# A change to a kernel

A Trainium2 kernel in raw Bass. Each change is traced through the code before it is run; then its result is given, and at the end why.

## The inputs

From the reference program:

~~~python
kernel_name = 'mk_metaformer_d1_conv_nchw256_r4_d8863b'
~~~

The reference program's inputs, by name, type and shape:

~~~text
x: float32 [16, 64, 56, 56]
L0_conv_weight: float32 [64, 64, 3, 3]
L0_conv_bias: float32 [64]
L0_ffn_W_gat: float32 [64, 16]
L0_ffn_att_src: float32 [4, 4]
L0_ffn_att_dst: float32 [4, 4]
L0_ffn_b_gat: float32 [16]
L0_ffn_ln_gamma: float32 [16]
L0_ffn_ln_beta: float32 [16]
L0_ffn_W1: float32 [4, 64, 128]
L0_ffn_b1: float32 [4, 128]
L0_ffn_W2: float32 [4, 128, 64]
L0_ffn_b2: float32 [4, 64]
L0_ffn_edge_index: int32 [2, 262144]
~~~

## The kernel

This version passes the check below. Parts that the changes do not touch are left out, as marked.

~~~python
# ... lines 1 to 4 stand in the diff
BF16 = mybir.dt.bfloat16
F16 = mybir.dt.float16
I32 = mybir.dt.int32
U32 = mybir.dt.uint32
U16 = mybir.dt.uint16
ALU = mybir.AluOpType
ACT = mybir.ActivationFunctionType
AX = mybir.AxisListType
P = 128
B, CH, HGT, WID = 16, 64, 56, 56
HALF_ROWS = HGT // 2
HALF = HALF_ROWS * WID
CHUNKS = 4
CHUNK = HALF // CHUNKS
CHUNK_ROWS = HALF_ROWS // CHUNKS
TAPS = 9
M = B * HGT * WID
TOK = 112
TOK_TILES = HALF // TOK
PARTS = 2
PART_CHUNKS = CHUNKS // PARTS
PTOK = 98
PTOK_TILES = HALF // PARTS // PTOK
UNITS = B * PARTS
assert PTOK_TILES * PTOK * PARTS == HALF and CHUNK % PTOK == 0
GROUP = 36
FLAT = B * CH * HGT * WID
# ... lines 32 to 36 left out
QUAD = P // CHUNKS
# ... lines 38 to 43 left out
HEADS, DIM = 4, 4
FEAT = HEADS * DIM
ROW = FEAT + 2 * HEADS
VALS = FEAT + HEADS
BLK = 1024
BLK_BITS, LO_BITS = 10, 7
HI = BLK // P
NB = M // BLK
NQ = M // P
SORT_TILES = 64
SG = ECOLS // SORT_TILES
STEP = 32
LINE = 4
# ... lines 57 to 59 left out
FIELDS = 2
# ... lines 61 to 64 left out
SLOT_COLS = RUN_COLS * RUN
U = 2
# ... lines 67 to 71 left out
G = UG * U
BUFS = 4
UNROLL = 4
# ... lines 75 to 82 left out
TWIN = 64
RANK_STEPS = 2 * NB
RANK_COLS = ECOLS // 2
PSUM_COLS = 512
assert NB <= TWIN and P == 2 * TWIN
EXPERTS, HID = 4, 128
GQ = 7
GATE_BUFS = 8
PAIR_COUNT = B // 2
SLICES = ((0, 1), (1, 2), (2, 4), (4, 6), (6, 8))
PAIR_Q = 2 * HGT * WID // P
PAIR_TURNS = PAIR_Q // GQ
SLICE_Q = max(z - a for a, z in SLICES) * PAIR_Q
assert PAIR_TURNS * GQ == PAIR_Q and PAIR_COUNT * PAIR_Q == NQ
# ... lines 97 to 110 left out
def rolled(eng, start, stop, sig, per_trip):
    first = sig.value
    with eng.Fori(start, stop) as i:
        sig.base, sig.k = (i - start) * per_trip + first, 0
        yield i
        assert sig.k == per_trip, sig.k
    sig.base, sig.k = first + (stop - start) * per_trip, 0
def build(nc, x, conv_w, conv_b, w_gat, att_src, att_dst, b_gat, ln_g, ln_b, w1, b1, w2, b2, edges, out):
    ctx = ExitStack()
    with ctx:
        def sb(name, shape, dt=F32):
            return ctx.enter_context(nc.sbuf_tensor(name, shape, dt))
        def sems(names):
            return {n: ctx.enter_context(nc.semaphore(n)) for n in names.split()}
# ... lines 125 to 128 left out
        x1_d = dram("x1_d", [B * CHUNKS, P, CHUNK])
        t_d = dram("t_d", [B * CHUNKS, P, CHUNK])
        mlp_d = dram("mlp_d", [B * CHUNKS, P, EXPERTS, CHUNK])
# ... lines 132 to 135 left out
        gate_d = dram("gate_d", [NQ // GQ, GQ, 3 * EXPERTS, P], BF16)
        ident = sb("ident", [P, P])
        ident_h = sb("ident_h", [P, P], BF16)
# ... lines 139 to 158 left out
        pick = sb("pick", [2 * 3 * EXPERTS, EXPERTS, P], BF16)
# ... lines 160 to 162 left out
        A = ctx.enter_context(nc.psum_tensor("A", [P, 4, 512], F32))
        C = ctx.enter_context(nc.psum_tensor("C", [P, 4, 512], F32))
        with ExitStack() as ph:
            def tb(name, shape, dt=F32):
                return ph.enter_context(nc.sbuf_tensor(name, shape, dt))
# ... lines 168 to 173 left out
            X, D = [], []
            for t, edge_t in ((X, src), (D, dst)):
                t.append(tb(f"pixels{len(X)}{len(D)}", [P, CHUNKS, CHUNK])[:])
                t.append(edge_t[:].bitcast(F32)[:, 0:HALF].rearrange("p (c n) -> p c n", c=CHUNKS))
            S = tb("S", [P, CHUNKS, CHUNK])
            Q = [tb(f"Q{k}", [P, HALF_ROWS + 2, WID + 2], BF16) for k in range(2)]
            std2 = tb("std2", [P, CHUNK])
            dev = tb("dev", [TOK, TOK_TILES, 2])
            rstd = tb("rstd", [TOK, TOK_TILES, 2])
            rows = tb("rows", [TOK, TOK_TILES, 2 * ROW])
# ... lines 184 to 250 left out
            def _(sp):
# ... lines 252 to 312 left out
                def store_rows(b):
                    hold(sp, s["rows_ready"], b + 1, s["sp_turns"])
                    for h in range(2):
                        sp.dma_start(node_img[b, h], rows[:, :, h * ROW:(h + 1) * ROW]).then_inc(s["rows_stored"], 16)
                def store_pair(i, more):
                    for k in range(2):
                        b = i * 2 + k
                        hold(sp, s["summed"], b + 1, s["sp_turns"])
                        sp.dma_start(x1_d[bass.ds(b * CHUNKS, CHUNKS)].rearrange("c p n -> p c n"), X[k]).then_inc(s[f"x1_stored{k}"], 16)
# ... lines 322 to 324 left out
                        sp.dma_start(t_d[bass.ds(b * CHUNKS, CHUNKS)].rearrange("c p n -> p c n"), D[k]).then_inc(s[f"t_stored{k}"], 16)
# ... lines 326 to 341 left out
            def _(pool):
# ... lines 343 to 387 left out
                for h in range(2):
                    mine = pick[:, :, h * CH:(h + 1) * CH]
# ... lines 390 to 409 left out
            def part_mean(pe, u):
# ... lines 411 to 414 left out
                for c in range(cs.start, cs.stop):
                    mm = pe.matmul(A[:, c, 0:CHUNK], halves[:], X[k][:, c, :], start=True, stop=True)
                mm.then_inc(s["mean_ready"], 1)
            def part_variance(pe, u):
                b, k, cs, part = part_of(u)
                pe.wait_ge(s["squared"], u + 1)
                squares = S[:, cs].rearrange("p c n -> p (c n)")
                for j in range(PTOK_TILES):
                    mm = pe.matmul(A[0:PTOK, cs.start, CHUNK + j * 2:CHUNK + (j + 1) * 2], squares[:, j * PTOK:(j + 1) * PTOK],
                                   halves[:].rearrange("p (h c) -> p h c", h=2)[:, :, 0], start=True, stop=True)
                mm.then_inc(s["var_ready"], 1)
            def part_spread(pe, u):
# ... lines 427 to 429 left out
                for j in range(PTOK_TILES):
                    for h in range(2):
                        mm = pe.matmul(A[h * CH:(h + 1) * CH, cs.start + j // per, (j % per) * PTOK:(j % per + 1) * PTOK],
                                       rstd1[:, part, j, h:h + 1].broadcast_to([PTOK, CH]), ident[0:PTOK, 0:PTOK], start=True, stop=True)
                mm.then_inc(s["rstd_spread"], 1)
            def rank_cols(q):
                return [slice((q % 2) * RANK_COLS + c * PSUM_COLS, (q % 2) * RANK_COLS + (c + 1) * PSUM_COLS) for c in range(RANK_COLS // PSUM_COLS)]
            def rank_step(pe, q):
# ... lines 438 to 443 left out
                for c, cols in enumerate(rank_cols(q)):
                    mm = pe.matmul(C[:, (q % 2) * 2 + c, :], twin_h[:, b:b + 1].broadcast_to([P, P]), base_h[:, cols], start=False, stop=True)
                mm.then_inc(s["rank_ready"], 1)
            def mean_of(pe, src_t, done):
                for c in range(CHUNKS):
                    mm = pe.matmul(A[:, c, 0:CHUNK], halves[:], src_t[:, c, :], start=True, stop=True)
                mm.then_inc(done, 1)
            VAR_AT = 512 - 2 * TOK_TILES
            def variance_of(pe, k, done):
                squares = S[:].rearrange("p c n -> p (c n)")
                for j in range(TOK_TILES):
                    mm = pe.matmul(C[0:TOK, k, VAR_AT + j * 2:VAR_AT + (j + 1) * 2], squares[:, j * TOK:(j + 1) * TOK],
                                   halves[:].rearrange("p (h c) -> p h c", h=2)[:, :, 0], start=True, stop=True)
                mm.then_inc(done, 1)
            def spread_rstd(pe, out_ps, done):
                for j in range(TOK_TILES):
                    for h in range(2):
                        mm = pe.matmul(out_ps[h * CH:(h + 1) * CH, j // 4, (j % 4) * TOK:(j % 4 + 1) * TOK],
# ... lines 462 to 464 left out
            def _(pe):
                pe.wait_ge(s["rank_const"], 2)
                for b in range(NB):
                    pe.wait_ge(s["masks_ready"], b + 1)
                    for c in range(4):
                        mm = pe.matmul(C[:, c, :], tally[:, TWIN - 1 - b:TWIN - 1 - b + P], mask_h[:, b % 2, c * PSUM_COLS:(c + 1) * PSUM_COLS],
# ... lines 471 to 475 left out
                for k in range(4):
                    mm = pe.matmul(A[:, k, 0:n], ones[0:TWIN, :], flat_count[0:TWIN, k * n:(k + 1) * n], start=True, stop=True)
                mm.then_inc(s["prefix_ready"], 1)
                pe.wait_ge(s["w_blocks"], 1)
                for t in range(TAPS):
                    mm = pe.transpose(C[:].bitcast(BF16)[:, t // 4, (t % 4) * P:(t % 4 + 1) * P], cw_bd[:, t, :], ident_h[:])
                mm.then_inc(s["w_turned"], 1)
                pe.wait_ge(s["w_ready"], 1)
                def sort_step(g, k, j, part=None):
# ... lines 485 to 489 left out
                    for t in range(STEP) if part is None else range(part * STEP // 2, (part + 1) * STEP // 2):
                        mm = pe.matmul(C[:, k, 0:FIELDS * SLOT_COLS], hot_lo[:, j, t // LINE, :, t % LINE], fields[:, t // LINE, :, t % LINE],
# ... lines 492 to 515 left out
                def convolve(i, k):
                    pe.wait_ge(s[f"c_loaded{k}"], i * 64 + 64)
                    for c in range(CHUNKS):
                        for t in range(TAPS):
                            r0 = c * CHUNK_ROWS + t // 3
                            mm = pe.matmul(A[:, c, 0:CHUNK], cw_t[:, t, :], Q[k][:, r0:r0 + CHUNK_ROWS, t % 3:t % 3 + WID],
                                           start=(t == 0), stop=(t == TAPS - 1))
                    mm.then_inc(s["conv_done"], 1)
                def project(b, k):
# ... lines 525 to 527 left out
                    for j in range(TOK_TILES):
                        mm = pe.matmul(C[0:TOK, 2 + j // 7, (j % 7) * 2 * ROW:(j % 7 + 1) * 2 * ROW],
# ... lines 530 to 614 left out
            def _(dve):
# ... lines 616 to 782 left out
                def part_scale(u):
                    b, k, cs, part = part_of(u)
                    dve.wait_ge(s["rstd_spread"], u + 1)
                    dve.tensor_tensor(D[k][:, cs], D[k][:, cs], A[:, cs, 0:CHUNK], ALU.mult).then_inc(s["normed"], 1)
# ... lines 787 to 823 left out
                def image_pair(i, last=False):
                    for k in range(2):
                        b, at = i * 2 + k, (i + SG // 4 + k, 1 - k)
# ... lines 827 to 832 left out
                        if sorts:
                            spread_step(*at, 0)
                            dve.wait_ge(s["spread_steps"], (at[0] * 2 + at[1]) * 2 * FIELDS + FIELDS)
# ... lines 836 to 839 left out
                        dve.tensor_tensor(D[k], X[k], A[:, :, 0:CHUNK], ALU.subtract).then_inc(s["centred2"], 1)
# ... lines 841 to 846 left out
                        dve.tensor_tensor(D[k], D[k], A[:, :, 0:CHUNK], ALU.mult).then_inc(s["tokens_ready"], 1)
# ... lines 848 to 857 left out
        with ExitStack() as ph:
            def tb(name, shape, dt=F32):
                return ph.enter_context(nc.sbuf_tensor(name, shape, dt))
# ... lines 861 to 878 left out
            mlp = tb("mlp", [P, EXPERTS, CHUNK])
# ... lines 880 to 904 left out
            LAST = NG - TRIPS * UNROLL
# ... lines 906 to 909 left out
            def _(sp):
# ... lines 911 to 925 left out
            def _(pool):
# ... lines 927 to 936 left out
            def _(act):
# ... lines 938 to 942 left out
                def turned_copy(g, half):
                    act.wait_ge(s["turned"], g * 2 + half + 1)
                    if not (isinstance(g, int) and g == 0):
                        act.wait_ge(s["picked_ready"], g * 2 - 1 + half)
                    for c in range(2):
                        t = half * G // 2 + c * 4
                        act.copy(lo_hot_t[:, t:t + 4, :].rearrange("p t e -> p (t e)"), A[:, c, :]).then_inc(s["turned_copied"], 1)
                def gelu(m, h, e):
                    v = (m * 2 + h) * EXPERTS + e
                    act.wait_ge(s["hidden"], v + 1)
                    act.activation(hid[:], A[:, 2, 0:CHUNK], ACT.Gelu, bias=b1s[:, e:e + 1]).then_inc(s["gelu_ready"], 1)
                def expert_out(m, h, e):
# ... lines 955 to 959 left out
                    act.activation(mlp[a, e, :], A[a, 3, 0:CHUNK], ACT.Identity, bias=b2s[a, e:e + 1]).then_inc(s["expert_out"], 1)
                    if e == EXPERTS - 1:
                        act.wait_ge(s["expert_out"], (m * 2 + h) * EXPERTS + EXPERTS)
                        act.sem_inc(s["act_turns2"], 1)
                        act.dma_start(mlp_d[m, a].rearrange("p e n -> p (e n)"), mlp[a].rearrange("p e n -> p (e n)")).then_inc(mlp_stored[h], 16)
                def stage_dst(g, k):
# ... lines 966 to 969 left out
                    for v in range(UG):
                        act.copy(dst_rows[:, k % 2, v], damp[:, bass.ds(qs[v], HI), :]).then_inc(s["dst_rows_ready"], 1)
                def body(i, k, with_mlp, last=False):
                    g = i * UNROLL + k
                    m, h = i * (UNROLL // 2) + k // 2, k % 2
                    left = LAST - 1 - k if last else UNROLL
# ... lines 976 to 997 left out
                for g in range(2):
                    for half in range(2):
                        turned_copy(g, half)
# ... lines 1001 to 1014 left out
            def _(pe):
                pe.wait_ge(s["amax_rows"], 1)
                pe.transpose(C[0:HEADS, 1, 0:P], amax[:], ident[:]).then_inc(s["amax_turned"], 1)
                pe.wait_ge(s["amax_diag"], 1)
                pe.matmul(A[:, 3, 0:HEADS], ones[0:HEADS, :], amax_d[:], start=True, stop=True).then_inc(s["amax_spread"], 1)
                def turn(g, k, half):
                    if half == 0:
                        pe.wait_ge(s["lo_hot_ready"], g + 1)
                    if not (isinstance(g, int) and g == 0 and half == 0):
                        pe.wait_ge(s["turned_copied"], g * 4 + half * 2)
                    for j in range(G // 2):
                        mm = pe.transpose(A[:, j // 4, (j % 4) * P:(j % 4 + 1) * P], lo_hot[:, k, half * G // 2 + j, :], ident[:])
                    mm.then_inc(s["turned"], 1)
                def pick_dst(g, k, half):
                    pe.wait_ge(s["turned_copied"], g * 4 + half * 2 + 2)
                    if half == 0 and not (isinstance(g, int) and g == 0):
                        pe.wait_ge(s["picked_read"], g)
                    pe.wait_ge(s["dst_rows_ready"], g * UG + (half + 1) * UG // 2)
                    for t in range(half * G // 2, (half + 1) * G // 2):
                        mm = pe.matmul(C[:, 0, t * HI * HEADS:(t + 1) * HI * HEADS], lo_hot_t[:, t, :],
                                       dst_rows[:, k % 2, t // U].rearrange("p h f -> p (h f)"), start=True, stop=True)
                    mm.then_inc(s["picked_ready"], 1)
                def scatter(g, k, pairs):
                    if pairs[0] == 0:
                        pe.wait_ge(s["spread_ready"], g + 1)
                    for w in pairs:
                        if w >= 2 or not (isinstance(g, int) and g == 0):
                            pe.wait_ge(s["pair_added"], g * PAIRS + w - 1)
                        for u in range(2 * w, 2 * w + 2):
                            bank, at = bank_of(u)
                            for j in range(U):
                                mm = pe.matmul(C[:, bank, at:at + HI * VALS], lo_hot[:, k % UNROLL, u * U + j, :],
                                               spread[:, u * U + j].rearrange("p h v -> p (h v)"), start=(j == 0), stop=(j == U - 1))
                        mm.then_inc(s["scattered"], 1)
                def up(m, h, e):
                    a = slice(h * CH, (h + 1) * CH)
                    if e == 0:
                        pe.wait_ge(s[f"t_loaded{h}"], m * 16 + 16)
                    pe.matmul(A[:, 2, 0:CHUNK], w1s[a, e, :], T[a, :], start=True, stop=True).then_inc(s["hidden"], 1)
# ... lines 1054 to 1056 left out
                def down(m, h, e):
# ... lines 1058 to 1061 left out
                    pe.matmul(A[h * CH:(h + 1) * CH, 3, 0:CHUNK], w2s[:, e, :], hid[:], start=True, stop=True).then_inc(s["expert_done"], 1)
# ... lines 1063 to 1088 left out
                for g in range(2):
                    for half in range(2):
                        turn(g, g, half)
                        pick_dst(g, g, half)
# ... lines 1093 to 1103 left out
            def _(dve):
# ... lines 1105 to 1111 left out
                def field(v, dt):
                    for h in range(PARTS_U):
                        a = slice(h * RUN_ROWS, (h + 1) * RUN_ROWS)
                        yield (mixed_i[a].rearrange("p (n t) -> p n t", t=U),
# ... lines 1116 to 1120 left out
                L(dve.scalar_tensor_tensor(out=mixed_i, in0=row_i, scalar=float(CODE_HALF), in1=mixed_i, op0=ALU.mult, op1=ALU.add))
# ... lines 1122 to 1141 left out
                L(dve.tensor_reduce(amax_t[:], C[0:HEADS, 1, 0:P], AX.X, ALU.max))
                dve.tensor_scalar(amax_d[:], ident[0:HEADS, 0:HEADS], amax_t[:], None, ALU.mult).then_inc(s["amax_diag"], 1)
                dve.wait_ge(s["amax_spread"], 1)
                L(dve.tensor_copy(amax[:], A[:, 3, 0:HEADS]))
                L(dve.tensor_tensor(na[:], a_dst, over_nodes(amax[:], HEADS), ALU.add))
                dve.tensor_scalar(na[:], na[:], 0.0, -0.8, ALU.max, ALU.mult).then_inc(s["dst_gaps"], 1)
# ... lines 1148 to 1151 left out
                L(dve.tensor_tensor(nb[:], slow, damp[:], ALU.mult))
                L(dve.tensor_tensor(nb[:], nb[:], fast, ALU.max))
                L(dve.tensor_copy(acc[:, :, FEAT:VALS], nb[:]))
                for h in range(HEADS):
                    L(dve.tensor_tensor(acc[:, :, h * DIM:(h + 1) * DIM], nodes[:, :, h * DIM:(h + 1) * DIM],
                                        nb[:, :, h:h + 1].broadcast_to([P, NQ, DIM]), ALU.mult))
                def pick_damp(g, k):
                    dve.wait_ge(s["picked_ready"], g * 2 + 2)
                    dve.tensor_tensor(picked[:], C[:, 0, 0:G * HI * HEADS].rearrange("p (t h f) -> p t f h", t=G, h=HI),
                                      hi_hot[:, k].rearrange("p t (k h) -> p t k h", k=1).broadcast_to([P, G, HEADS, HI]),
                                      ALU.mult).then_inc(s["picked_read"], 1)
                    dve.wait_ge(s["picked_read"], g + 1)
                    L(dve.tensor_reduce(dst_damp, picked[:], AX.X, ALU.add))
                def weigh(g, i, k):
                    weight = vals[:, :, FEAT:VALS]
                    dve.wait_ge(gathered[k % BUFS], (i * (UNROLL // BUFS) + k // BUFS + 1) * (G * 16))
                    L(dve.tensor_tensor(weight, gath[:, k % BUFS, :, FEAT:FEAT + HEADS], dst_damp, ALU.mult))
                    L(dve.tensor_tensor(weight, gath[:, k % BUFS, :, FEAT + HEADS:ROW], weight, ALU.max))
                    dve.tensor_tensor(vals[:, :, 0:FEAT].rearrange("p t (h d) -> p t h d", h=HEADS),
                                      gath[:, k % BUFS, :, 0:FEAT].rearrange("p t (h d) -> p t h d", h=HEADS),
                                      weight.rearrange("p t (h k) -> p t h k", k=1).broadcast_to([P, G, HEADS, DIM]),
                                      ALU.mult).then_inc(s["rows_used"], 1)
                def spread_out(g, k):
                    dve.wait_ge(s["rows_used"], g + 1)
                    dve.tensor_tensor(spread[:], hi_hot[:, k].rearrange("p t (h k) -> p t h k", k=1).broadcast_to([P, G, HI, VALS]),
                                      vals.rearrange("p t (k v) -> p t k v", k=1).broadcast_to([P, G, HI, VALS]),
                                      ALU.mult).then_inc(s["spread_ready"], 1)
                def add_up(g):
                    qs = unit_blocks(dve, g)
                    for u in range(UG):
                        bank, at = bank_of(u)
# ... lines 1183 to 1185 left out
                        L(dve.tensor_tensor(here, here, C[:, bank, at:at + HI * VALS].rearrange("p (h v) -> p h v", h=HI), ALU.add))
                        if u % 2:
                            dve.sem_inc(s["pair_added"], 1)
                def body(i, k, last=False):
                    g = i * UNROLL + k
                    left = LAST - 1 - k if last else UNROLL
                    if left >= 2:
                        one_hots(g + 2, (k + 2) % UNROLL)
                    if left >= 1:
                        pick_damp(g + 1, (k + 1) % UNROLL)
                    add_up(g)
                    if left >= 1:
                        weigh(g + 1, i + (k + 1) // UNROLL, (k + 1) % UNROLL)
                        spread_out(g + 1, (k + 1) % UNROLL)
                pick_damp(0, 0)
                weigh(0, 0, 0)
                spread_out(0, 0)
                with rolled(dve, 0, TRIPS, step, UNROLL * (4 + UG)) as i:
                    for k in range(UNROLL):
                        body(i, k)
                for k in range(LAST):
                    body(TRIPS, k, True)
        with ExitStack() as ph:
            def tb(name, shape, dt=F32):
                return ph.enter_context(nc.sbuf_tensor(name, shape, dt))
            NBUF = 9
            gate_t = tb("gate_t", [2 * 3 * EXPERTS, 2, PAIR_Q, P], BF16)
            gate_rows = tb("gate_rows", [GQ * 3 * EXPERTS, GATE_BUFS, P], BF16)
            parts = tb("parts", [P, SLICE_Q, 3 * EXPERTS], BF16)
            scaled = tb("scaled", [P, SLICE_Q, FEAT])
            order = tb("order", [P, EXPERTS])
            beta = tb("beta", [P, EXPERTS])
# ... lines 1218 to 1227 stand in the diff
            block = ph.enter_context(nc.Block())
            PER = 2 * CHUNKS
            STEPS = B * CHUNKS
# ... lines 1231 to 1258 stand in the diff
                    for h in range(2):
                        sp.dma_start(out_rows[n // CHUNKS, n % CHUNKS, h], X1[h * CH:(h + 1) * CH, k]).then_inc(chunk_out[k], 16)
# ... lines 1261 to 1340 stand in the diff
            def _(dve):
                step = Signal(s["vstep3"])
                def L(instr):
                    link(dve, instr, step)
                for e in range(EXPERTS):
                    L(dve.memset(order[:, e:e + 1], float(EXPERTS - 1 - e)))
                L(dve.tensor_reduce(beta[:], vecs[:, 2, :].rearrange("p (h d) -> p d h", h=HEADS), AX.X, ALU.add))
                def choose(k):
                    a, z = SLICES[k]
                    q, n = slice(a * PAIR_Q, z * PAIR_Q), (z - a) * PAIR_Q
                    def over(v, m):
                        return v.rearrange("p (k f) -> p k f", k=1).broadcast_to([P, n, m])
                    def wide(v, m):
                        return v.broadcast_to([P, n, m])
# ... lines 1355 to 1417 stand in the diff
    import numpy as _np
    import concourse.bacc as _bacc
    from concourse.bass_utils import run_bass_kernel_spmd as _run
    nc = _bacc.Bacc("TRN2", target_bir_lowering=False, num_devices=1)
    arrays, args = {}, []
    for name in _INS:
        a = _np.ascontiguousarray(inputs[name])
        arrays[f"in_{name}"] = a
        args.append(nc.dram_tensor(f"in_{name}", a.shape, mybir.dt.from_np(a.dtype), kind="ExternalInput").ap())
    args.append(nc.dram_tensor("out_0", (B, CH, HGT, WID), F32, kind="ExternalOutput").ap())
    build(nc, *args)
    r = _run(nc, [arrays], core_ids=[0])
    return r.results[0]["out_0"]
~~~

## The check

Each version is built for the chip and then run in the instruction-level simulator with its race detector on. The run must end, and the outputs must be finite and agree with the reference within bounds. A version can fail by a data race, a semaphore race, a deadlock, NaN or inf, wrong values, a read of memory that it has not written, or a refusal by the build. The simulator fills memory that was never written with NaN and refuses most reads of bytes that still belong to an earlier tile.

## Change 1, to the kernel above

~~~diff
--- before.py
+++ after.py
@@ -1,4 +1,5 @@
 from contextlib import ExitStack, contextmanager
+from itertools import islice
 import concourse.bass as bass
 from concourse import mybir
 F32 = mybir.dt.float32
@@ -1218,10 +1219,9 @@
             mlp = tb("mlp3", [P, NBUF, EXPERTS, CHUNK])
             X1 = tb("X1", [P, NBUF, CHUNK])
             gated = tb("gated", [P, 2, EXPERTS, CHUNK])
-            pairs = tb("pairs", [P, 2, 2, CHUNK])
             four = tb("four", [P, 2, CHUNK])
             s = sems("vstep3 scaled_ready sqvar_ready squares_ready sqrt_ready exp_in exp_ready gates_split gates_turned gates_copied "
-                     "gate_ready gated_ready paired_v paired_p added summed3 gate_loaded0 gate_loaded1")
+                     "gate_ready gated_ready added copied summed3 gate_loaded0 gate_loaded1")
             gate_stored = [ctx.enter_context(nc.semaphore(f"gate_stored{k}")) for k in range(GATE_BUFS)]
             chunk_in = [ctx.enter_context(nc.semaphore(f"chunk_in{k}")) for k in range(NBUF)]
             chunk_out = [ctx.enter_context(nc.semaphore(f"chunk_out{k}")) for k in range(NBUF)]
@@ -1231,28 +1231,48 @@
             LAG = 2
             SHIFT_Q, SHIFT_L = HALF // P, HALF % P
             out_rows = out.rearrange("b c (s k r) w -> b k s c (r w)", s=2, k=CHUNKS)
-            sums_of = (A[:, 0:2, 0:CHUNK], A[:, 2:4, 0:CHUNK], C[:, 0:2, 0:CHUNK])
+            sums_of = (A[:, 0:2, 0:CHUNK], A[:, 2:4, 0:CHUNK])
+            total_of = (C[:, 0, 0:CHUNK], C[:, 1, 0:CHUNK])
             turned_of = (C[0:GQ * 3 * EXPERTS, 2, 0:P // 2].bitcast(BF16), C[0:GQ * 3 * EXPERTS, 3, 0:P // 2].bitcast(BF16))
-            def pair_on_vector(n):
-                return n % 4 == 3
-            def paired(n):
-                mine = pair_on_vector(n)
-                return s["paired_v" if mine else "paired_p"], sum(pair_on_vector(m) == mine for m in range(n + 1))
-            def in_turn(choose, combine):
-                choose(0)
-                for k in range(len(SLICES)):
-                    if k + 1 < len(SLICES):
-                        choose(k + 1)
-                    for p in range(*SLICES[k]):
-                        combine(p)
+            HEAD_START, PORTIONS, CHOOSE_STEPS, TURNS = 2, PER, 37, 3
+            def beside(n):
+                for k, (a, z) in enumerate(SLICES):
+                    at = n - (a - HEAD_START) * PER
+                    if k >= HEAD_START and 0 <= at < 2 * PER:
+                        return k, at
+                return None, 0
+            def turns_beside(n):
+                k, at = beside(n)
+                if k is None or at < PORTIONS:
+                    return range(0)
+                a, z = SLICES[k]
+                first = a * PAIR_TURNS + (at - PORTIONS) * TURNS
+                return range(min(first, z * PAIR_TURNS), min(first + TURNS, z * PAIR_TURNS))
+            def stored(i):
+                return gate_stored[i % GATE_BUFS], 16 * (i // GATE_BUFS + 1)
             @block.sync
             def _(sp):
                 def load(n):
                     k = n % NBUF
                     sp.dma_start(mlp[:, k], mlp_d[n]).then_inc(chunk_in[k], 16)
                     sp.dma_start(X1[:, k], x1_d[n]).then_inc(chunk_in[k], 16)
+                def load_gates(p):
+                    half = p % 2
+                    rows = gate_d.rearrange("k q e l -> e (k q) l")
+                    low, high = gate_t[0:3 * EXPERTS, half], gate_t[3 * EXPERTS:2 * 3 * EXPERTS, half].rearrange("e q l -> e (q l)")
+                    q0, first = p * PAIR_Q, P - SHIFT_L
+                    for i in range(p * PAIR_TURNS, (p + 1) * PAIR_TURNS):
+                        sp.wait_ge(*stored(i))
+                    if p >= 2:
+                        sp.wait_ge(s["gate_ready"], (p - 1) * PER * 2)
+                    sp.dma_start(low, rows[:, q0:q0 + PAIR_Q, :]).then_inc(s[f"gate_loaded{half}"], 16)
+                    sp.dma_start(high[:, 0:first], rows[:, q0 + SHIFT_Q, SHIFT_L:P]).then_inc(s[f"gate_loaded{half}"], 16)
+                    sp.dma_start(high[:, first:first + (PAIR_Q - SHIFT_Q - 1) * P].rearrange("e (q l) -> e q l", l=P),
+                                 rows[:, q0 + SHIFT_Q + 1:q0 + PAIR_Q, :]).then_inc(s[f"gate_loaded{half}"], 16)
                 for n in range(NBUF):
                     load(n)
+                for p in range(HEAD_START):
+                    load_gates(p)
                 for n in range(STEPS):
                     k = n % NBUF
                     sp.wait_ge(s["summed3"], n + 1)
@@ -1261,80 +1281,97 @@
                     if n >= LAG and n - LAG + NBUF < STEPS:
                         sp.wait_ge(chunk_out[(n - LAG) % NBUF], 32 * ((n - LAG) // NBUF + 1))
                         load(n - LAG + NBUF)
+                    if n % (2 * PER) == 2 * PER - 3 and n // PER + 1 < PAIR_COUNT:
+                        load_gates(n // PER + 1)
+                    if n % (2 * PER) == 1 and n > PER:
+                        load_gates(n // PER + 1)
                 for k in range(NBUF):
                     sp.wait_ge(chunk_out[k], 32 * len(range(k, STEPS, NBUF)))
             @block.scalar
             def _(act):
-                def load_gates(p):
-                    half = p % 2
-                    rows = gate_d.rearrange("k q e l -> e (k q) l")
-                    low, high = gate_t[0:3 * EXPERTS, half], gate_t[3 * EXPERTS:2 * 3 * EXPERTS, half].rearrange("e q l -> e (q l)")
-                    q0, first = p * PAIR_Q, P - SHIFT_L
-                    act.dma_start(low, rows[:, q0:q0 + PAIR_Q, :]).then_inc(s[f"gate_loaded{half}"], 16)
-                    act.dma_start(high[:, 0:first], rows[:, q0 + SHIFT_Q, SHIFT_L:P]).then_inc(s[f"gate_loaded{half}"], 16)
-                    act.dma_start(high[:, first:first + (PAIR_Q - SHIFT_Q - 1) * P].rearrange("e (q l) -> e q l", l=P),
-                                  rows[:, q0 + SHIFT_Q + 1:q0 + PAIR_Q, :]).then_inc(s[f"gate_loaded{half}"], 16)
-                def stored(i):
-                    return gate_stored[i % GATE_BUFS], 16 * (i // GATE_BUFS + 1)
-                for k, (a, z) in enumerate(SLICES):
-                    q = slice(a * PAIR_Q, z * PAIR_Q)
+                def squares(k):
+                    q = slice(SLICES[k][0] * PAIR_Q, SLICES[k][1] * PAIR_Q)
                     act.wait_ge(s["scaled_ready"], k + 1)
                     act.activation(acc[:, q, 0:FEAT], acc[:, q, 0:FEAT], ACT.Square).then_inc(s["sqvar_ready"], 1)
+                def deviation(k):
+                    q = slice(SLICES[k][0] * PAIR_Q, SLICES[k][1] * PAIR_Q)
                     act.wait_ge(s["squares_ready"], k + 1)
                     act.activation(na[:, q, 1], na[:, q, 0], ACT.Sqrt, bias=eps_t[:], scale=1.0 / FEAT).then_inc(s["sqrt_ready"], 1)
+                def exponents(k):
+                    q = slice(SLICES[k][0] * PAIR_Q, SLICES[k][1] * PAIR_Q)
                     act.wait_ge(s["exp_in"], k + 1)
                     act.activation(nb[:, q], nb[:, q], ACT.Exp).then_inc(s["exp_ready"], 1)
-                    for i in range(a * PAIR_TURNS, z * PAIR_TURNS):
-                        act.wait_ge(s["gates_turned"], i + 1)
-                        if i >= GATE_BUFS:
-                            act.wait_ge(*stored(i - GATE_BUFS))
-                        act.copy(gate_rows[:, i % GATE_BUFS, :], turned_of[i % 2]).then_inc(s["gates_copied"], 1)
-                        act.wait_ge(s["gates_copied"], i + 1)
-                        act.dma_start(gate_d[i].rearrange("q e l -> (q e) l"), gate_rows[:, i % GATE_BUFS, :]).then_inc(gate_stored[i % GATE_BUFS], 16)
-                    for p in range(a, z):
-                        for i in range(p * PAIR_TURNS, (p + 1) * PAIR_TURNS):
-                            act.wait_ge(*stored(i))
-                        if p >= 2:
-                            act.wait_ge(s["gate_ready"], (p - 1) * PER * 2)
-                        load_gates(p)
+                def gates_out(i):
+                    act.wait_ge(s["gates_turned"], i + 1)
+                    if i >= GATE_BUFS:
+                        act.wait_ge(*stored(i - GATE_BUFS))
+                    act.copy(gate_rows[:, i % GATE_BUFS, :], turned_of[i % 2]).then_inc(s["gates_copied"], 1)
+                    act.wait_ge(s["gates_copied"], i + 1)
+                    act.dma_start(gate_d[i].rearrange("q e l -> (q e) l"), gate_rows[:, i % GATE_BUFS, :]).then_inc(gate_stored[i % GATE_BUFS], 16)
+                def total_out(n):
+                    act.wait_ge(s["added"], n + 1)
+                    if n >= 2:
+                        act.wait_ge(s["summed3"], n - 1)
+                    act.copy(four[:, n % 2], total_of[n % 2]).then_inc(s["copied"], 1)
+                parts_of_choice = {1: squares, 2: deviation, 3: exponents}
+                for k in range(HEAD_START):
+                    squares(k)
+                    deviation(k)
+                    exponents(k)
+                    for i in range(SLICES[k][0] * PAIR_TURNS, SLICES[k][1] * PAIR_TURNS):
+                        gates_out(i)
+                for n in range(STEPS):
+                    if n:
+                        total_out(n - 1)
+                    k, at = beside(n)
+                    if k is not None and at in parts_of_choice:
+                        parts_of_choice[at](k)
+                    for i in turns_beside(n):
+                        gates_out(i)
+                total_out(STEPS - 1)
                 for i in range(PAIR_COUNT * PAIR_TURNS - GATE_BUFS, PAIR_COUNT * PAIR_TURNS):
                     act.wait_ge(*stored(i))
             @block.tensor
             def _(pe):
-                def turn_gates(k):
-                    a, z = SLICES[k]
+                def turn_gates(k, i):
                     pe.wait_ge(s["gates_split"], k + 1)
-                    for i in range(a * PAIR_TURNS, z * PAIR_TURNS):
-                        if i >= 2:
-                            pe.wait_ge(s["gates_copied"], i - 1)
-                        at = (i - a * PAIR_TURNS) * GQ
-                        pe.transpose(turned_of[i % 2], parts[:, at:at + GQ, :].rearrange("p q e -> p (q e)"), ident_h[:]).then_inc(s["gates_turned"], 1)
-                def spread_gates(p):
-                    pe.wait_ge(s[f"gate_loaded{p % 2}"], (p // 2 + 1) * 48)
-                    for n in range(p * PER, (p + 1) * PER):
-                        at = (n % PER) // CHUNKS * HGT * WID + n % CHUNKS * CHUNK
-                        for j in range(2):
-                            w = n * 2 + j
-                            if w >= 3:
-                                pe.wait_ge(s["gated_ready"], w - 2)
-                            for e in range(2):
-                                mm = pe.matmul(sums_of[w % 3][:, e], pick[:, 2 * j + e, :], gate_t[:, p % 2].rearrange("e q l -> e (q l)")[:, at:at + CHUNK],
-                                               start=True, stop=True)
-                            mm.then_inc(s["gate_ready"], 1)
-                in_turn(turn_gates, spread_gates)
+                    if i >= 2:
+                        pe.wait_ge(s["gates_copied"], i - 1)
+                    at = (i - SLICES[k][0] * PAIR_TURNS) * GQ
+                    pe.transpose(turned_of[i % 2], parts[:, at:at + GQ, :].rearrange("p q e -> p (q e)"), ident_h[:]).then_inc(s["gates_turned"], 1)
+                def spread_gates(n):
+                    p, at = n // PER, (n % PER) // CHUNKS * HGT * WID + n % CHUNKS * CHUNK
+                    if n % PER == 0:
+                        pe.wait_ge(s[f"gate_loaded{p % 2}"], (p // 2 + 1) * 48)
+                    for j in range(2):
+                        w = n * 2 + j
+                        if w >= 2:
+                            pe.wait_ge(s["gated_ready"], w - 1)
+                        for e in range(2):
+                            mm = pe.matmul(sums_of[j][:, e], pick[:, 2 * j + e, :], gate_t[:, p % 2].rearrange("e q l -> e (q l)")[:, at:at + CHUNK],
+                                           start=True, stop=True)
+                        mm.then_inc(s["gate_ready"], 1)
+                def add_experts(n):
+                    pe.wait_ge(s["gated_ready"], n * 2 + 2)
+                    if n >= 2:
+                        pe.wait_ge(s["copied"], n - 1)
+                    for e in range(EXPERTS):
+                        mm = pe.matmul(total_of[n % 2], ident[:], gated[:, n % 2, e, :], start=(e == 0), stop=(e == EXPERTS - 1))
+                    mm.then_inc(s["added"], 1)
+                for k in range(HEAD_START):
+                    for i in range(SLICES[k][0] * PAIR_TURNS, SLICES[k][1] * PAIR_TURNS):
+                        turn_gates(k, i)
+                for n in range(STEPS):
+                    spread_gates(n)
+                    if n:
+                        add_experts(n - 1)
+                    for i in turns_beside(n):
+                        turn_gates(beside(n)[0], i)
+                add_experts(STEPS - 1)
             @block.gpsimd
             def _(pool):
                 for n in range(STEPS):
-                    if not pair_on_vector(n):
-                        pool.wait_ge(s["gated_ready"], n * 2 + 2)
-                        if n >= 2:
-                            pool.wait_ge(s["added"], n - 1)
-                        pool.tensor_tensor(pairs[:, n % 2], gated[:, n % 2, 0:2], gated[:, n % 2, 2:4], ALU.add).then_inc(s["paired_p"], 1)
-                    pool.wait_ge(*paired(n))
-                    if n >= 2:
-                        pool.wait_ge(s["summed3"], n - 1)
-                    pool.tensor_tensor(four[:, n % 2], pairs[:, n % 2, 0], pairs[:, n % 2, 1], ALU.add).then_inc(s["added"], 1)
-                    pool.wait_ge(s["added"], n + 1)
+                    pool.wait_ge(s["copied"], n + 1)
                     pool.wait_ge(chunk_in[n % NBUF], (n // NBUF + 1) * 32)
                     pool.tensor_tensor(X1[:, n % NBUF], X1[:, n % NBUF], four[:, n % 2], ALU.add).then_inc(s["summed3"], 1)
             @block.vector
@@ -1355,63 +1392,94 @@
                     dev, den = acc[:, q, 0:FEAT], acc[:, q, FEAT:VALS]
                     stat, logit, mine = na[:, q], nb[:, q], scaled[:, 0:n]
                     L(dve.tensor_scalar(stat, den, 1e-16, None, ALU.add))
+                    yield
                     L(dve.reciprocal(logit, stat))
+                    yield
                     by_head = dev.rearrange("p q (h d) -> p q h d", h=HEADS)
                     L(dve.tensor_tensor(by_head, by_head, logit.rearrange("p q (h d) -> p q h d", d=1).broadcast_to([P, n, HEADS, DIM]), ALU.mult))
+                    yield
                     L(dve.tensor_tensor(dev, dev, over(vecs[:, 0, :], FEAT), ALU.add))
+                    yield
                     L(dve.tensor_reduce(stat[:, :, 0], dev, AX.X, ALU.add))
+                    yield
                     L(dve.tensor_scalar(stat[:, :, 1], stat[:, :, 0], 1.0 / FEAT, None, ALU.mult))
+                    yield
                     L(dve.tensor_tensor(dev, dev, wide(stat[:, :, 1:2], FEAT), ALU.subtract))
+                    yield
                     dve.tensor_tensor(mine, dev, over(vecs[:, 1, :], FEAT), ALU.mult).then_inc(s["scaled_ready"], 1)
+                    yield
                     dve.wait_ge(s["scaled_ready"], k + 1)
                     L(dve.tensor_tensor(mine[:, :, 0:8], mine[:, :, 0:8], mine[:, :, 8:16], ALU.add))
+                    yield
                     L(dve.tensor_tensor(logit, mine[:, :, 0:4], mine[:, :, 4:8], ALU.add))
+                    yield
                     dve.wait_ge(s["sqvar_ready"], k + 1)
                     dve.tensor_reduce(stat[:, :, 0], dev, AX.X, ALU.add).then_inc(s["squares_ready"], 1)
+                    yield
                     dve.wait_ge(s["sqrt_ready"], k + 1)
                     L(dve.reciprocal(stat[:, :, 2], stat[:, :, 1]))
+                    yield
                     L(dve.tensor_tensor(logit, logit, wide(stat[:, :, 2:3], EXPERTS), ALU.mult))
+                    yield
                     L(dve.tensor_tensor(logit, logit, over(beta[:], EXPERTS), ALU.add))
+                    yield
                     L(dve.tensor_scalar(stat, logit, 1.0 / HEADS, None, ALU.mult))
+                    yield
                     top, total = acc[:, q, 8:9], acc[:, q, 9]
                     rank, beat = acc[:, q, 0:EXPERTS], acc[:, q, EXPERTS:2 * EXPERTS]
                     L(dve.tensor_reduce(acc[:, q, 8], stat, AX.X, ALU.max))
+                    yield
                     dve.tensor_tensor(logit, stat, wide(top, EXPERTS), ALU.subtract).then_inc(s["exp_in"], 1)
+                    yield
                     L(dve.tensor_copy(rank, over(order[:], EXPERTS)))
+                    yield
                     for d in range(1, EXPERTS):
                         m = EXPERTS - d
                         L(dve.tensor_tensor(beat[:, :, 0:m], stat[:, :, 0:m], stat[:, :, d:EXPERTS], ALU.is_ge))
+                        yield
                         L(dve.tensor_tensor(rank[:, :, 0:m], rank[:, :, 0:m], beat[:, :, 0:m], ALU.subtract))
+                        yield
                         L(dve.tensor_tensor(rank[:, :, d:EXPERTS], rank[:, :, d:EXPERTS], beat[:, :, 0:m], ALU.add))
+                        yield
                     L(dve.tensor_scalar(rank, rank, 1.5, None, ALU.is_lt))
+                    yield
                     dve.wait_ge(s["exp_ready"], k + 1)
                     L(dve.tensor_tensor(logit, logit, rank, ALU.mult))
+                    yield
                     L(dve.tensor_reduce(total, logit, AX.X, ALU.add))
+                    yield
                     L(dve.reciprocal(acc[:, q, 8], total))
+                    yield
                     L(dve.tensor_tensor(logit, logit, wide(top, EXPERTS), ALU.mult))
+                    yield
                     if k:
                         dve.wait_ge(s["gates_turned"], a * PAIR_TURNS)
                     for r in range(3):
                         part = parts[:, 0:n, r * EXPERTS:(r + 1) * EXPERTS]
                         if r < 2:
                             L(dve.tensor_copy(part, logit))
+                            yield
                             L(dve.tensor_tensor(logit, logit, part, ALU.subtract))
+                            yield
                         else:
                             dve.tensor_copy(part, logit).then_inc(s["gates_split"], 1)
-                def combine(p):
-                    for n in range(p * PER, (p + 1) * PER):
-                        dve.wait_ge(chunk_in[n % NBUF], (n // NBUF + 1) * 32)
-                        if n >= 2:
-                            dve.wait_ge(*paired(n - 2))
-                        for j in range(2):
-                            w = n * 2 + j
-                            dve.wait_ge(s["gate_ready"], w + 1)
-                            dve.tensor_tensor(gated[:, n % 2, 2 * j:2 * j + 2], mlp[:, n % NBUF, 2 * j:2 * j + 2], sums_of[w % 3], ALU.mult).then_inc(s["gated_ready"], 1)
-                        if pair_on_vector(n):
-                            dve.wait_ge(s["gated_ready"], n * 2 + 2)
-                            dve.wait_ge(s["added"], n - 1)
-                            dve.tensor_tensor(pairs[:, n % 2], gated[:, n % 2, 0:2], gated[:, n % 2, 2:4], ALU.add).then_inc(s["paired_v"], 1)
-                in_turn(choose, combine)
+                            yield
+                for k in range(HEAD_START):
+                    for _ in choose(k):
+                        pass
+                for n in range(STEPS):
+                    dve.wait_ge(chunk_in[n % NBUF], (n // NBUF + 1) * 32)
+                    if n >= 2:
+                        dve.wait_ge(s["added"], n - 1)
+                    for j in range(2):
+                        dve.wait_ge(s["gate_ready"], n * 2 + j + 1)
+                        dve.tensor_tensor(gated[:, n % 2, 2 * j:2 * j + 2], mlp[:, n % NBUF, 2 * j:2 * j + 2], sums_of[j], ALU.mult).then_inc(s["gated_ready"], 1)
+                    k, at = beside(n)
+                    if k is not None and at < PORTIONS:
+                        if at == 0:
+                            steps, left = choose(k), CHOOSE_STEPS
+                        for _ in islice(steps, -(-left // (PORTIONS - at)) if at + 1 < PORTIONS else None):
+                            left -= 1
 _INS = ['x', 'L0_conv_weight', 'L0_conv_bias', 'L0_ffn_W_gat', 'L0_ffn_att_src', 'L0_ffn_att_dst', 'L0_ffn_b_gat',
         'L0_ffn_ln_gamma', 'L0_ffn_ln_beta', 'L0_ffn_W1', 'L0_ffn_b1', 'L0_ffn_W2', 'L0_ffn_b2', 'L0_ffn_edge_index']
 def kernel(**inputs):
~~~

### Trace

1. Hunks in order.
 - The import adds `islice`.
 - Allocation: `pairs` goes; semaphores `paired_v` and `paired_p` go; `copied` comes.
 - `sums_of` shrinks to A banks 0-1 and 2-3. New `total_of` is C banks 0 and 1. `turned_of` keeps C banks 2 and 3.
 - `beside`, `turns_beside` and `stored` are new helpers.
 - SP takes over `load_gates`, which writes the `gate_t` halves.
 - ACT is split into `squares`, `deviation`, `exponents`, `gates_out` and `total_out` (C to `four`).
 - PE gets `add_experts` and per-step turns.
 - Pool keeps one add per step.
 - DVE `choose` becomes a generator, spread over steps.

2. Constants. PAIR_Q = 2·3136/128 = 49, PAIR_TURNS = 7, PER = 8, STEPS = 64, CHUNK = 392. `beside` gives k=2 for n 0..15 (a=2), k=3 for 16..31, k=4 for 32..47, then None. `turns_beside` at n=8 gives 14..16, n=9 gives 17..19, n=10 gives 20..22, n=11 gives 23..25, n=12 gives 26..27, and n=13 is empty because of the `min`. For k=4 the last turn is 55 at n=44. Head start covers 0..13. All 56 turns appear once, in the same order on PE and ACT.

3. Does CHOOSE_STEPS = 37 match the yields? Ten up to the second `logit` sum, `squares_ready` is 11, `sqrt_ready` is waited in 12, `exp_in` is 17, the rank copy 18, nine in the d loop (27), `is_lt` 28, four more to 32, then 33..37 for the three parts. It is 37. Portions are 5,5,5,5,5,4,4, then `None` drains the last 4. `islice` stops without pulling an extra element, and its count is evaluated before `left` falls. No instruction is lost.

4. Could ACT and DVE wait on each other in those portions? DVE ends portion 1 (n=1) having issued step 8, `scaled_ready`. ACT at n=1 does `total_out(0)`, then `squares(2)`. `total_out(0)` needs `added` 1, from PE `add_experts(0)`, which follows `spread_gates(1)` and needs `gated_ready` 2, given by DVE at n=0. At n=2 DVE first multiplies, then step 11 waits `sqvar_ready` 3 (ACT at n=1) and step 12 waits `sqrt_ready` 3. ACT's `deviation` at n=2 follows `total_out(1)`, needing `added` 2; PE `add_experts(1)` needs `gated_ready` 4, already given. `exp_in` is raised in portion 3, ACT's `exponents` runs at n=3, and DVE waits for it in step 29, portion 5. No ring forms.

5. Steady state, middle n=20. DVE waits `added` 19, so `add_experts(18)` has read `gated[:, 0]` before it is overwritten. PE `spread_gates(20)`: w=40 waits `gated_ready` 39 and w=41 waits 40, so operation w-2, the last reader of those A banks, is done. `add_experts(19)` waits `gated_ready` 40 and `copied` 18, so `total_out(17)` has left C bank 1. `total_out(19)` waits `added` 20 and `summed3` 18, so Pool has finished with `four[:, 1]`. Pool waits `copied` 20. Each buffer of two has both directions waited.

6. PSUM collisions? PE and DVE meet on A only with two-bank halves guarded by the w-1 wait. PE and ACT meet on C: banks 0/1 through `added` and `copied`, banks 2/3 through `gates_turned` and `pe.wait_ge(s["gates_copied"], i - 1)`. The Trainium skill's PSUM page asks for guarding by bank, and PE matmuls complete in program order, so the increment on the last `mm` covers its group. `start=(e == 0)` clears only that bank's bits, where no other group is open. A row of 392 fp32 fits in 512.

7. Is the new matmul legal and right? `ident` is [P, P] F32, `gated` default F32, and the output is fp32 PSUM. ident.T @ gated summed over e gives the old four-way sum. The ACT copy reads PSUM into SBUF; Pool touches only SBUF, so it never meets PSUM.

8. SP's `load_gates`. The head start waits `stored(0..13)`, from ACT's DMAs, which depend only on DVE and PE head starts. In the loop n=13, 29, 45 load p=2, 4, 6 and n=17, 33, 49 load p=3, 5, 7; n=61 is excluded by `n // PER + 1 < PAIR_COUNT`. For p=2 the wait is `gate_ready` 16, all of pair 0's reads of half 0. For p=7 it is 96, covering n<48, hence pair 5. Overwrites are ordered.

9. Does SP reach them in time? p=2 needs `summed3` 14 and turns 14..20, issued by ACT by n=10. PE first wants it at n=16, waiting `gate_loaded0` 96; `summed3` 14 needs `add_experts(13)`, which PE issues at n=14. p=3 comes after `summed3` 18 and is wanted at n=24. p=7 comes after `summed3` 50 and is wanted at n=56. No cycle. SP's chunk loads stay up to nine ahead, so DVE's `chunk_in` does not depend on a stalled load.

10. Shared semaphores. `gate_stored` has one DMA in flight per slot, since `gates_out` waits `stored(i - GATE_BUFS)`. `gate_loaded` p+2 is issued only after `gate_ready`, which follows PE's wait for p, so 48 and 96 cannot be met by a mixture. `chunk_in` gets its next 32 only after `summed3`, past both readers.

11. PE turns inside the loop: at n=8, turn 14 waits `gates_split` 3, raised by DVE at the end of n=7. Turn 16 waits `gates_copied` 15, ACT's `gates_out(14)` after `total_out(7)`, which needs `added` 8; PE issues `add_experts(7)` before the turns. `parts` is rewritten for k=3 at n=22 only after `gates_turned` 28, reached at n=12.

12. Interleaving in `choose`: the multiplies put between its steps touch `gated`, `mlp` and A only. `acc`, `na` and `nb` keep their waits in place, and ACT's writes are bracketed by `scaled_ready`/`sqvar_ready`, `squares_ready`/`sqrt_ready` and `exp_in`/`exp_ready`. The body of `link` is left out, but the sequence of L calls is unchanged. `scaled` is rewritten at the next slice's step 8, after L-linked reads.

13. Removed Pool waits: `gated_ready` moves to `add_experts`, and the `added` and `summed3` guards move to DVE and ACT. The tail runs `add_experts(63)`, `total_out(63)` and Pool's last step, and SP waits all `chunk_out`. SBUF shrinks.

14. Weighing: no fault met. The riskiest new access is the refill of `gate_t` from SP, closed by `sp.wait_ge(s["gate_ready"], (p - 1) * PER * 2)` and the `stored(i)` waits. The forecast is a pass; what remains is in unprinted lines.

Verdict before the run: it passes the check (chance of passing: 88 in 100).

### Result

The version passed the check. It also gave the right result on a Trainium2 chip.

## Why change 1 passed

A near version was refused by the build:

~~~text
ValueError: I-18501 (InstTensorTensor): ins[1], tensor 'C', is in PSUM, which the Pool engine (nc.gpsimd) cannot read or write, and the compiler refuses it. Issue this instruction on nc.vector or nc.scalar, or give it a tensor in SBUF
  line 1461, in kernel: build(nc, *args)
  line 1335, in build: @block.gpsimd
  line 1340, in _: pool.tensor_tensor(X1[:, n % NBUF], X1[:, n % NBUF], total_of[n % 2], ALU.add).then_inc(s["summed3"], 1)
~~~

From that version to this one (the hunks that bear on the fault; 3 others are left out):

~~~diff
--- before.py
+++ after.py
@@ -1220,6 +1220,7 @@
             X1 = tb("X1", [P, NBUF, CHUNK])
             gated = tb("gated", [P, 2, EXPERTS, CHUNK])
+            four = tb("four", [P, 2, CHUNK])
             s = sems("vstep3 scaled_ready sqvar_ready squares_ready sqrt_ready exp_in exp_ready gates_split gates_turned gates_copied "
-                     "gate_ready gated_ready added summed3 gate_loaded0 gate_loaded1")
+                     "gate_ready gated_ready added copied summed3 gate_loaded0 gate_loaded1")
             gate_stored = [ctx.enter_context(nc.semaphore(f"gate_stored{k}")) for k in range(GATE_BUFS)]
             chunk_in = [ctx.enter_context(nc.semaphore(f"chunk_in{k}")) for k in range(NBUF)]
@@ -1257,52 +1282,62 @@
                         sp.wait_ge(chunk_out[(n - LAG) % NBUF], 32 * ((n - LAG) // NBUF + 1))
                         load(n - LAG + NBUF)
+                    if n % (2 * PER) == 2 * PER - 3 and n // PER + 1 < PAIR_COUNT:
+                        load_gates(n // PER + 1)
+                    if n % (2 * PER) == 1 and n > PER:
+                        load_gates(n // PER + 1)
                 for k in range(NBUF):
                     sp.wait_ge(chunk_out[k], 32 * len(range(k, STEPS, NBUF)))
             @block.scalar
             def _(act):
-                def load_gates(p):
-                    half = p % 2
-                    rows = gate_d.rearrange("k q e l -> e (k q) l")
-                    low, high = gate_t[0:3 * EXPERTS, half], gate_t[3 * EXPERTS:2 * 3 * EXPERTS, half].rearrange("e q l -> e (q l)")
-                    q0, first = p * PAIR_Q, P - SHIFT_L
-                    act.dma_start(low, rows[:, q0:q0 + PAIR_Q, :]).then_inc(s[f"gate_loaded{half}"], 16)
-                    act.dma_start(high[:, 0:first], rows[:, q0 + SHIFT_Q, SHIFT_L:P]).then_inc(s[f"gate_loaded{half}"], 16)
-                    act.dma_start(high[:, first:first + (PAIR_Q - SHIFT_Q - 1) * P].rearrange("e (q l) -> e q l", l=P),
-                                  rows[:, q0 + SHIFT_Q + 1:q0 + PAIR_Q, :]).then_inc(s[f"gate_loaded{half}"], 16)
-                def stored(i):
-                    return gate_stored[i % GATE_BUFS], 16 * (i // GATE_BUFS + 1)
-                for k, (a, z) in enumerate(SLICES):
-                    q = slice(a * PAIR_Q, z * PAIR_Q)
+                def squares(k):
+                    q = slice(SLICES[k][0] * PAIR_Q, SLICES[k][1] * PAIR_Q)
                     act.wait_ge(s["scaled_ready"], k + 1)
                     act.activation(acc[:, q, 0:FEAT], acc[:, q, 0:FEAT], ACT.Square).then_inc(s["sqvar_ready"], 1)
+                def deviation(k):
+                    q = slice(SLICES[k][0] * PAIR_Q, SLICES[k][1] * PAIR_Q)
                     act.wait_ge(s["squares_ready"], k + 1)
                     act.activation(na[:, q, 1], na[:, q, 0], ACT.Sqrt, bias=eps_t[:], scale=1.0 / FEAT).then_inc(s["sqrt_ready"], 1)
+                def exponents(k):
+                    q = slice(SLICES[k][0] * PAIR_Q, SLICES[k][1] * PAIR_Q)
                     act.wait_ge(s["exp_in"], k + 1)
                     act.activation(nb[:, q], nb[:, q], ACT.Exp).then_inc(s["exp_ready"], 1)
-                    for i in range(a * PAIR_TURNS, z * PAIR_TURNS):
-                        act.wait_ge(s["gates_turned"], i + 1)
-                        if i >= GATE_BUFS:
-                            act.wait_ge(*stored(i - GATE_BUFS))
-                        act.copy(gate_rows[:, i % GATE_BUFS, :], turned_of[i % 2]).then_inc(s["gates_copied"], 1)
-                        act.wait_ge(s["gates_copied"], i + 1)
-                        act.dma_start(gate_d[i].rearrange("q e l -> (q e) l"), gate_rows[:, i % GATE_BUFS, :]).then_inc(gate_stored[i % GATE_BUFS], 16)
-                    for p in range(a, z):
-                        for i in range(p * PAIR_TURNS, (p + 1) * PAIR_TURNS):
-                            act.wait_ge(*stored(i))
-                        if p >= 2:
-                            act.wait_ge(s["gate_ready"], (p - 1) * PER * 2)
-                        load_gates(p)
+                def gates_out(i):
+                    act.wait_ge(s["gates_turned"], i + 1)
+                    if i >= GATE_BUFS:
+                        act.wait_ge(*stored(i - GATE_BUFS))
+                    act.copy(gate_rows[:, i % GATE_BUFS, :], turned_of[i % 2]).then_inc(s["gates_copied"], 1)
+                    act.wait_ge(s["gates_copied"], i + 1)
+                    act.dma_start(gate_d[i].rearrange("q e l -> (q e) l"), gate_rows[:, i % GATE_BUFS, :]).then_inc(gate_stored[i % GATE_BUFS], 16)
+                def total_out(n):
+                    act.wait_ge(s["added"], n + 1)
+                    if n >= 2:
+                        act.wait_ge(s["summed3"], n - 1)
+                    act.copy(four[:, n % 2], total_of[n % 2]).then_inc(s["copied"], 1)
+                parts_of_choice = {1: squares, 2: deviation, 3: exponents}
+                for k in range(HEAD_START):
+                    squares(k)
+                    deviation(k)
+                    exponents(k)
+                    for i in range(SLICES[k][0] * PAIR_TURNS, SLICES[k][1] * PAIR_TURNS):
+                        gates_out(i)
+                for n in range(STEPS):
+                    if n:
+                        total_out(n - 1)
+                    k, at = beside(n)
+                    if k is not None and at in parts_of_choice:
+                        parts_of_choice[at](k)
+                    for i in turns_beside(n):
+                        gates_out(i)
+                total_out(STEPS - 1)
                 for i in range(PAIR_COUNT * PAIR_TURNS - GATE_BUFS, PAIR_COUNT * PAIR_TURNS):
                     act.wait_ge(*stored(i))
             @block.tensor
             def _(pe):
-                def turn_gates(k):
-                    a, z = SLICES[k]
+                def turn_gates(k, i):
                     pe.wait_ge(s["gates_split"], k + 1)
-                    for i in range(a * PAIR_TURNS, z * PAIR_TURNS):
-                        if i >= 2:
-                            pe.wait_ge(s["gates_copied"], i - 1)
-                        at = (i - a * PAIR_TURNS) * GQ
-                        pe.transpose(turned_of[i % 2], parts[:, at:at + GQ, :].rearrange("p q e -> p (q e)"), ident_h[:]).then_inc(s["gates_turned"], 1)
+                    if i >= 2:
+                        pe.wait_ge(s["gates_copied"], i - 1)
+                    at = (i - SLICES[k][0] * PAIR_TURNS) * GQ
+                    pe.transpose(turned_of[i % 2], parts[:, at:at + GQ, :].rearrange("p q e -> p (q e)"), ident_h[:]).then_inc(s["gates_turned"], 1)
                 def spread_gates(n):
                     p, at = n // PER, (n % PER) // CHUNKS * HGT * WID + n % CHUNKS * CHUNK
@@ -1320,23 +1355,24 @@
                     pe.wait_ge(s["gated_ready"], n * 2 + 2)
                     if n >= 2:
-                        pe.wait_ge(s["summed3"], n - 1)
+                        pe.wait_ge(s["copied"], n - 1)
                     for e in range(EXPERTS):
                         mm = pe.matmul(total_of[n % 2], ident[:], gated[:, n % 2, e, :], start=(e == 0), stop=(e == EXPERTS - 1))
                     mm.then_inc(s["added"], 1)
                 for k in range(HEAD_START):
-                    turn_gates(k)
+                    for i in range(SLICES[k][0] * PAIR_TURNS, SLICES[k][1] * PAIR_TURNS):
+                        turn_gates(k, i)
                 for n in range(STEPS):
                     spread_gates(n)
                     if n:
                         add_experts(n - 1)
-                    if slice_after(n) is not None:
-                        turn_gates(slice_after(n))
+                    for i in turns_beside(n):
+                        turn_gates(beside(n)[0], i)
                 add_experts(STEPS - 1)
             @block.gpsimd
             def _(pool):
                 for n in range(STEPS):
-                    pool.wait_ge(s["added"], n + 1)
+                    pool.wait_ge(s["copied"], n + 1)
                     pool.wait_ge(chunk_in[n % NBUF], (n // NBUF + 1) * 32)
-                    pool.tensor_tensor(X1[:, n % NBUF], X1[:, n % NBUF], total_of[n % 2], ALU.add).then_inc(s["summed3"], 1)
+                    pool.tensor_tensor(X1[:, n % NBUF], X1[:, n % NBUF], four[:, n % 2], ALU.add).then_inc(s["summed3"], 1)
             @block.vector
             def _(dve):
~~~

The new sum lands in PSUM: `add_experts` accumulates four matmuls into `total_of[n % 2]`, which is C bank 0 or 1. The final add runs on Pool, which has no PSUM port; this is the PSUM page's rule and also the message's. The line that keeps it legal is `act.copy(four[:, n % 2], total_of[n % 2]).then_inc(s["copied"], 1)`, so Pool reads only SBUF: `X1` and `four`.

The near version lacked `four`, `copied` and `total_out`. Its Pool line took `total_of[n % 2]` as second input, which is exactly the message's `ins[1], tensor 'C'`, refused at build.

The staging copy adds handovers, each closed. PE reuses a C bank after `pe.wait_ge(s["copied"], n - 1)`: for n=20 that is copied 19, so `total_out(18)` has read bank 0. ACT reuses `four` after `act.wait_ge(s["summed3"], n - 1)`, and Pool waits `copied` n + 1. DVE rewrites `gated` after `added` n - 1, so PE has read that slot. In the near version PE waited on `summed3` because Pool was the reader of C; now ACT is the reader, and `copied` is the matching signal.

The trace in hindsight. Step 7 decided it: "Pool touches only SBUF" names the fact that separates this version from the near one, though step 14 ranks the `gate_t` refill as riskiest. Step 1 lists `stored` among the new helpers, but it only moves out of the ACT block. Step 9 overstates with chunk loads that "stay up to nine ahead". Nine are loaded only at the start; step n loads n + 7, so at n=13 the loads of chunks through 20 have been issued. Its conclusion survives, since by `summed3` 14 ACT has issued the stores of turns 14 to 20 that `load_gates(2)` waits for. The 37 yields, the turns 14..27 at n=8..12 and the loads at n=13 and 17 recount correctly. Step 12 rested on the left-out body of `link`; the pass settles that doubt for the check, and the right result on the chip agrees.

To carry over. When an elementwise sum moves onto TensorE, its result is in PSUM: check that a Pool consumer is fed through an ACT or DVE copy into SBUF, and that PE's reuse wait follows the engine that now reads the bank.
